# A change to a kernel

A Trainium2 kernel in raw Bass. Each change is traced through the code before it is run; then its result is given, and at the end why.

## The inputs

The reference program's inputs, by name, type and shape:

~~~text
L0_attn_x: float32 [16, 256, 128]
L0_attn_ddlerp_w: float32 [128, 128]
L0_attn_mix_r: float32 [128]
L0_attn_mix_k: float32 [128]
L0_attn_mix_v: float32 [128]
L0_attn_mix_g: float32 [128]
L0_attn_mix_w: float32 [128]
L0_attn_r_w: float32 [128, 128]
L0_attn_k_w: float32 [128, 128]
L0_attn_v_w: float32 [128, 128]
L0_attn_g_w: float32 [128, 128]
L0_attn_w_w: float32 [128, 128]
L0_attn_out_w: float32 [128, 128]
L0_attn_gn_weight: float32 [128]
L0_attn_gn_bias: float32 [128]
L0_ffn_w_gate: float32 [352, 128]
L0_ffn_w_up: float32 [352, 128]
L0_ffn_w_down: float32 [128, 352]
L0_c: float32 [16, 128]
L0_wmod: float32 [128, 768]
L1_attn_W_in: float32 [128, 512]
L1_attn_b_in: float32 [512]
L1_attn_conv_w: float32 [256, 1, 4]
L1_attn_conv_b: float32 [256]
L1_attn_W_bc: float32 [256, 512]
L1_attn_b_bc: float32 [512]
L1_attn_log_decay: float32 [256]
L1_attn_W_out: float32 [256, 128]
L1_attn_b_out: float32 [128]
L1_ffn_gate_w: float32 [128, 32]
L1_ffn_shared_gate_w: float32 [128, 256]
L1_ffn_shared_up_w: float32 [128, 256]
L1_ffn_shared_down_w: float32 [256, 128]
L1_ffn_routed_gate_w: float32 [32, 128, 256]
L1_ffn_routed_up_w: float32 [32, 128, 256]
L1_ffn_routed_down_w: float32 [32, 256, 128]
L1_c: float32 [16, 128]
L1_wmod: float32 [128, 768]
~~~

## The kernel

This version passes the check below. Parts that the changes do not touch are left out, as marked.

~~~python
from contextlib import ExitStack, contextmanager
import concourse.bass as bass
from concourse import mybir
F32 = mybir.dt.float32
I32 = mybir.dt.int32
U32 = mybir.dt.uint32
BF16 = mybir.dt.bfloat16
F32R = mybir.dt.float32r
ALU = mybir.AluOpType
ACT = mybir.ActivationFunctionType
AX = mybir.AxisListType
P = 128
B, T, D = 16, 256, 128
NTOK = B * T
BLK = 512
SEQS = BLK // T
TILES = BLK // P
NB = NTOK // BLK
# ... lines 19 to 26 left out
QBLK = 16
FF = 352
FFC = [(0, 128), (128, 128), (256, 96)]
ROUND = 1.5 * 2.0 ** 22
EXPONENT = 0x7F800000
SIXTH = float.fromhex("0x1.555558p-3")
DI = 256
CONV = 4
E = 32
FI = 256
NSLOT = NTILE + E
SA, CA, GA, SB_, CB, GB = range(6)
MAGIC = 2.0 ** 23
def blocks(eng, body, n=NB):
    with eng.Fori(0, n // 2 - 1) as i:
        for u in (0, 1):
            body(i * 2 + u, u, i, True)
# ... lines 44 to 56 stand in the diff
    load(1, 1)
    with sp.Fori(0, n // 2 - 1) as i:
        for u in (0, 1):
            used(i * 2 + u)
            load(i * 2 + (u + 2), u)
def blk(j):
    return bass.ds(j * BLK, BLK)
# ... lines 64 to 66 left out
    def sem(name):
        taken.append(nc.alloc_semaphore(name=prefix + name))
        return taken[-1]
# ... lines 70 to 72 left out
class Chain:
    def __init__(self, eng, sem):
        self.eng, self.sem, self.n = eng, sem, 0
    def link(self, ins):
        ins.then_inc(self.sem, 1)
        self.n += 1
        self.eng.wait_ge(self.sem, self.n)
def seqs(ap):
    return ap.rearrange("p (s t) -> p s t", s=SEQS)
class Norm:
    def __init__(self, nc, sb, sem, name, bank, mod, shift, scale, source_tokens):
# ... lines 84 to 100 left out
    def setup_pool(self, pool):
        pool.memset(self.half[:], -0.5).then_inc(self.s_half, 1)
        pool.wait_ge(self.s_half, 1)
    def setup_act(self, act):
        act.sem_inc(self.s_h, 1)
    def dve_stats(self, dve, j, u):
        for k in range(TILES):
            last = dve.bn_stats(self.stats[:, u, k, :], self.tokens(u, k))
        last.then_inc(self.s_stats, 1)
        dve.wait_ge(self.s_stats, j + 1)
        dve.sem_inc(self.s_seen, 1)
        for k in range(TILES):
            last = dve.bn_aggr(self.mv[:, u, k, :], self.stats[:, u, k, :])
        last.then_inc(self.s_mean, 1)
        dve.wait_ge(self.s_mean, j + 1)
        dve.tensor_scalar(self.ve[:, u, :], self.mv[:, u, :, 1], LN_EPS, None, ALU.add).then_inc(self.s_ve, 1)
    def pool_rstd(self, pool, j, u):
        pool.wait_ge(self.s_ve, j + 1)
        pool.tensor_tensor(self.rstd[:, u, :], self.ve[:, u, :], self.half[:], ALU.pow).then_inc(self.s_rstd, 1)
    def dve_normalise(self, dve, j, u):
        dve.wait_ge(self.s_rstd, j + 1)
        for k in range(TILES):
            last = dve.tensor_scalar(self.xhat[:, u, k * P:(k + 1) * P], self.tokens(u, k),
                                     self.mv[:, u, k, 0:1], self.rstd[:, u, k:k + 1],
                                     ALU.subtract, ALU.mult)
        last.then_inc(self.s_xhat, 1)
    def pe_turn(self, pe, ident, j, u):
        pe.wait_ge(self.s_xhat, j + 1)
        pe.wait_ge(self.s_h, j + 1)
        for k in range(TILES):
            last = pe.transpose(self.bank[:, k * P:(k + 1) * P], self.xhat[:, u, k * P:(k + 1) * P], ident[:])
        last.then_inc(self.s_turned, 1)
    def act_modulate(self, act, j, u, out):
        act.wait_ge(self.s_turned, j + 1)
        for s in range(SEQS):
            col = j * SEQS + s
            last = act.activation(out(s), self.bank[:, s * T:(s + 1) * T], ACT.Identity,
                                  bias=self.mod[:, self.shift, bass.ds(col, 1)],
                                  scale=self.mod[:, self.scale, bass.ds(col, 1)])
# ... lines 140 to 164 stand in the diff
def setup(nc, a, k, bank, empty, sorted_rows):
    with ExitStack() as ctx:
        sb = lambda n, s, dt=F32: ctx.enter_context(nc.sbuf_tensor("s0_" + n, s, dt))
        sem = ctx.enter_context(phase_semaphores(nc, "s0_"))
        raw = sb("raw", [P, 7, P])
        NQ = 6 * P + FF
        ffraw = sb("ffraw", [P, NQ])
        ffq = sb("ffq", [P, NQ])
        qt = quant_buffers(sb, "q", NQ)
# ... lines 174 to 185 left out
        s_clear, s_pool, s_dve, s_ident = sem("ffn_cleared"), sem("pool_steps"), sem("dve_steps"), sem("ident_made")
        s_silu, s_condp, s_condT, s_modp = sem("silu_cond"), sem("cond_turned"), sem("condT_ready"), sem("mod_ready")
        s_rawp, s_ffq, s_ffp, s_act = sem("raw_turned"), sem("ffn_quantised"), sem("ffn_turned"), sem("act_steps")
        s_const, s_adec = sem("constants_made"), sem("decay_ready")
        with nc.Block() as block:
            @block.sync
            def _(sp):
# ... lines 193 to 197 left out
                for m, name in enumerate(("gate", "up")):
# ... lines 199 to 202 left out
                    sp.dma_start(ffraw[0:FF - 2 * P, o + 2 * P:o + 3 * P], w[2 * P:FF, :]).then_inc(s_ff, 16)
                sp.dma_start(ffraw[:, 6 * P:NQ], a["L0_ffn_w_down"]).then_inc(s_ff, 16)
# ... lines 205 to 209 left out
            def _(pool):
# ... lines 211 to 221 left out
                c.link(pool.affine_select(out=k["before"][:], in_=k["before"][:], compare_op=ALU.is_gt, fill=0.0,
                                          base=0, pattern=[[1, P]], channel_multiplier=-1))
# ... lines 224 to 227 left out
                pool.wait_ge(s_dve, 1)
# ... lines 229 to 231 left out
            def _(act):
# ... lines 233 to 238 left out
                with nc.allow_non_contiguous_dma(reason="vectors of one value per partition"):
                    for dst, src in loads:
                        act.dma_start(dst, src).then_inc(s_vec, 16)
# ... lines 242 to 252 left out
                act.activation(k["w0"][:, 0:4, :], bank[0][:].rearrange("p (m e) -> p m e", e=P), ACT.Copy)
                act.activation(k["w0"][:, 4:7, :], bank[1][:, 0:3 * P].rearrange("p (m e) -> p m e", e=P), ACT.Copy)
                act.wait_ge(s_ffp, 9)
                act.activation(k["gu0"][:, 0:FF], bank[4][:, 0:FF], ACT.Copy)
                act.activation(k["gu0"][:, FF:2 * FF], bank[5][:, 0:FF], ACT.Copy)
                act.activation(k["d0"][:, 0:2, :], bank[6][:, 0:2 * P].rearrange("p (m e) -> p m e", e=P), ACT.Copy)
                act.activation(k["d0"][0:96, 2, :], bank[6][0:96, 2 * P:3 * P], ACT.Copy)
# ... lines 260 to 262 left out
                act.wait_ge(s_zero, 16)
            @block.vector
            def _(dve):
                c = Chain(dve, s_dve)
                dve.memset(ffraw[:], 0.0).then_inc(s_clear, 1)
                c.link(dve.memset(empty, 0.0))
# ... lines 269 to 276 stand in the diff
                    c.link(dve.tensor_copy(mod[:], bank[3][:, layer * 6 * B:(layer + 1) * 6 * B].rearrange("p (m b) -> p m b", m=6)))
                    for n, (scale, gate) in enumerate(((CA, GA), (CB, GB))):
                        c.link(dve.tensor_scalar(mod[:, scale, :], mod[:, scale, :], 1.0, None, ALU.add))
                        c.link(dve.scalar_tensor_tensor(out=mag[:, layer, n, :], in0=mod[:, gate, :], scalar=-1.0,
                                                        in1=mod[:, gate, :], op0=ALU.mult, op1=ALU.max))
                        c.link(dve.tensor_scalar(mag[:, layer, n, :], mag[:, layer, n, :], 0.25, None, ALU.max))
                        c.link(dve.tensor_scalar(mod[:, gate, :], mod[:, gate, :], 0.0, 2.0, ALU.is_ge, ALU.mult))
                        c.link(dve.scalar_tensor_tensor(out=mod[:, gate, :], in0=mod[:, gate, :], scalar=-1.0,
                                                        in1=mag[:, layer, n, :], op0=ALU.add, op1=ALU.mult))
                dve.wait_ge(s_ident, 1)
                dve.wait_ge(s_const, 1)
                c.link(dve.tensor_reduce(e8[:], k["ident"][:].rearrange("p (h v) -> p v h", v=DH), AX.X, ALU.add))
# ... lines 289 to 291 left out
                c.link(dve.tensor_tensor(k["centre"][:], k["ident"][:], k["mean"][:], ALU.subtract))
# ... lines 293 to 305 left out
            def _(pe):
                pe.wait_ge(s_ident, 1)
                pe.wait_ge(s_silu, 1)
                pe.transpose(bank[2][:, 0:2 * B], conds[:], k["ident"][0:2 * B, 0:2 * B]).then_inc(s_condp, 1)
# ... lines 310 to 317 left out
                for m in range(7):
                    pe.transpose(bank[m // 4][:, (m % 4) * P:(m % 4 + 1) * P], raw[:, m, :], k["ident"][:]).then_inc(s_rawp, 1)
                pe.wait_ge(s_ffq, 1)
                for m in range(2):
                    for n, (o, w) in enumerate(FFC):
                        pe.transpose(bank[4 + m][:, o:o + w], ffq[0:w, (3 * m + n) * P:(3 * m + n + 1) * P],
                                     k["ident"][0:w, 0:w]).then_inc(s_ffp, 1)
                for n, (o, w) in enumerate(FFC):
                    pe.transpose(bank[6][0:w, n * P:(n + 1) * P], ffq[:, 6 * P + o:6 * P + o + w], k["ident"][:]).then_inc(s_ffp, 1)
def attention0_in(nc, a, k, bank, out):
# ... lines 328 to 330 left out
    with ExitStack() as ctx:
        sb = lambda n, s, dt=F32: ctx.enter_context(nc.sbuf_tensor("s1_" + n, s, dt))
        sem = ctx.enter_context(phase_semaphores(nc, "s1_"))
        x = sb("x", [P, 2, TILES, D])
        hp = sb("hp", [P, 2, SEQS, T + 1])
        th, dd, diff, pp, qq, d2, sg, sw = (sb(n, [P, BLK]) for n in ("th", "dd", "diff", "pp", "qq", "d2", "sg", "sw"))
        mixed = sb("mixed", [P, n5, BLK])
        decay0 = sb("decay0", [P, 1])
        norm = Norm(nc, sb, sem, "n", bank[0], k["mod"][0], SA, CA, lambda u, t: x[:, u, t, :])
        s_x = [sem("x_loaded0"), sem("x_loaded1")]
        s_pad, s_ddp, s_tanh, s_dd = sem("pads_zeroed"), sem("ddlerp_product"), sem("tanh_ready"), sem("dd_ready")
        s_diff, s_p, s_q, s_d2, s_mix = (sem(n) for n in ("diff_ready", "pp_ready", "qq_ready", "d2_ready", "mix_ready"))
# ... lines 343 to 346 left out
        before = lambda u: hp[:, u, :, 0:T]
        bias = k["vec"]
        with nc.Block() as block:
            @block.sync
            def _(sp):
                load_pairs(sp, lambda j, u: sp.dma_start(x[:, u], xv[:, bass.ds(j * TILES, TILES), :]).then_inc(s_x[u], 16),
                           lambda j: sp.wait_ge(norm.s_xhat, j + 1))
            @block.gpsimd
            def _(pool):
                pool.sem_inc(s_dec, 1)
# ... lines 357 to 359 left out
                def body(j, u, i, more):
                    if more:
                        norm.pool_rstd(pool, j + 1, 1 - u)
                    pool.wait_ge(s_p, j + 1)
                    pool.tensor_tensor(seqs(qq[:]), before(u), seqs(pp[:]), ALU.add).then_inc(s_q, 1)
                    pool.wait_ge(s_sw, j + 1)
                    pool.tensor_tensor(out[WW][:, blk(j)], sw[:], decay0[:].to_broadcast([P, BLK]), ALU.mult).then_inc(s_dec, 1)
                blocks(pool, body)
                pool.wait_ge(s_dec, NB + 1)
                pool.memset(out[WW][:].rearrange("p (b t) -> p b t", b=B)[:, :, 0:1], 0.0)
            @block.vector
            def _(dve):
                dve.memset(hp[:, :, :, 0:1], 0.0).then_inc(s_pad, 1)
                dve.sem_inc(s_gate, 1)
# ... lines 374 to 377 left out
                def body(j, u, i, more):
                    norm.h_ready(dve, j)
                    dve.tensor_tensor(seqs(diff[:]), now(u), before(u), ALU.subtract).then_inc(s_diff, 1)
# ... lines 381 to 389 left out
                    dve.tensor_tensor(d2[:], diff[:], pp[:], ALU.subtract).then_inc(s_d2, 1)
                    dve.wait_ge(s_d2, j + 1)
                    dve.wait_ge(s_q, j + 1)
                    for n, (what, _) in enumerate(order):
                        col = (0, 1, 2, 3, 4)[what]
                        dve.scalar_tensor_tensor(out=mixed[:, n, :], in0=d2[:], scalar=bias[:, col:col + 1], in1=qq[:],
                                                 op0=ALU.mult, op1=ALU.add).then_inc(s_mix, 1)
# ... lines 397 to 444 left out
def attention0_out(nc, a, k, bank, inp, X):
    RR, KK, VV, GG, WW = range(5)
    with ExitStack() as ctx:
        sb = lambda n, s, dt=F32: ctx.enter_context(nc.sbuf_tensor("s2_" + n, s, dt))
        sem = ctx.enter_context(phase_semaphores(nc, "s2_"))
# ... lines 450 to 467 left out
        with nc.Block() as block:
# ... lines 469 to 473 left out
            def _(pool):
# ... lines 475 to 491 left out
                def main(j, u, i, more, behind):
                    if more:
                        lower_parts(j + 1, 1 - u)
                    add_pair(j, 0)
                    if behind:
                        newton(j - 1)
                    for q in range(1, NPAIR):
                        add_pair(j, q)
# ... lines 500 to 502 left out
            def _(pe):
# ... lines 504 to 537 left out
                def main(j, u, i, more, behind):
# ... lines 539 to 569 left out
            def _(dve):
                dve.sem_inc(s_kv, 2)
                dve.sem_inc(s_st, 2)
                dve.sem_inc(s_prod, 2)
                dve.sem_inc(s_pair, NPAIR)
                dve.sem_inc(s_t1, 2)
                dve.sem_inc(s_X, 1)
# ... lines 577 to 600 left out
                def tail_gate(j):
                    dve.wait_ge(s_t1, j + 3)
                    dve.scalar_tensor_tensor(out=y[:], in0=t1[:], scalar=k["vec"][:, 6:7], in1=inp[GG][:, blk(j)],
                                             op0=ALU.add, op1=ALU.mult).then_inc(s_y, 1)
# ... lines 605 to 613 left out
                def main(j, u, i, more, behind):
# ... lines 615 to 642 left out
            def _(act):
                act.sem_inc(s_xT, 1)
                act.sem_inc(s_rstd, 1)
                act.preload_act_table_set("natural_log_exp_and_others")
                act.wait_ge(s_eps, 1)
                def tail(j, u, i):
# ... lines 649 to 662 left out
                    act.activation(xT[:], bank[XB][:], ACT.Copy).then_inc(s_xT, 1)
                blocks(act, lambda j, u, i, more: tail(j, u, i))
class BlockNorm:
    def __init__(self, nc, sb, sem, k, X, turned, bank, mod, shift, scale):
        self.k, self.X, self.turned = k, X, turned
        self.xs = sb("xs", [P, 2, BLK])
        self.s_x = [sem("x_copied0"), sem("x_copied1")]
        self.s_xt = sem("x_turned")
        self.norm = Norm(nc, sb, sem, "n", bank, mod, shift, scale, lambda u, t: turned[:, t * P:(t + 1) * P])
    def sp_copies(self, sp):
        load_pairs(sp, lambda j, u: sp.dma_start(self.xs[:, u, :], self.X[:, blk(j)]).then_inc(self.s_x[u], 16),
                   lambda j: sp.wait_ge(self.s_xt, j + 1))
    def pe_turn_x(self, pe, j, u, i):
        pe.wait_ge(self.s_x[u], (i + 1) * 16)
        for t in range(TILES):
            last = pe.transpose(self.turned[:, t * P:(t + 1) * P], self.xs[:, u, t * P:(t + 1) * P], self.k["ident"][:])
        last.then_inc(self.s_xt, 1)
    def dve_stats(self, dve, j, u):
        dve.wait_ge(self.s_xt, j + 1)
        self.norm.dve_stats(dve, j, u)
    def pool(self, pool):
        self.norm.setup_pool(pool)
        self.norm.pool_rstd(pool, 0, 0)
        blocks(pool, lambda j, u, i, more: self.norm.pool_rstd(pool, j + 1, 1 - u) if more else None)
def mlp0(nc, a, k, bank, X, experts):
    with ExitStack() as ctx:
        sb = lambda n, s, dt=F32: ctx.enter_context(nc.sbuf_tensor("s3_" + n, s, dt))
# ... lines 690 to 713 stand in the diff
                    norm.h_ready(pe, j)
                    pe.wait_ge(s_hqT, j + 1)
                    for t in range(nt):
                        last = pe.transpose(H[:, t * P:(t + 1) * P], h[:, t * P:(t + 1) * P], k["ident"][:])
                    last.then_inc(s_ht, 1)
                def turn_hq(j):
                    pe.wait_ge(s_hq, j + 1)
                    for t in range(nt):
                        last = pe.transpose(H[:, t * P:(t + 1) * P], hq[:, t * P:(t + 1) * P], k["ident"][:])
                    last.then_inc(s_hqt, 1)
                def gate_up(j):
                    pe.wait_ge(s_hqT, j + 2)
                    pe.wait_ge(s_hidT, j * 3 + 3)
                    for t in range(nt):
                        pe.wait_ge(s_hid, j * nt + t + 1)
# ... lines 729 to 782 stand in the diff
                        last = dve.scalar_tensor_tensor(out=xb, in0=DOWN[:, s * T:(s + 1) * T],
# ... lines 784 to 790 stand in the diff
                    act.dma_start(experts[:, :, o:o + w], a[f"L1_ffn_routed_{name}_w"].rearrange("e p i -> p e i")).then_inc(s_w, 16)
                for c in range(2):
                    act.dma_start(experts[:, :, 2 * FI + c * D:2 * FI + (c + 1) * D],
# ... lines 794 to 821 stand in the diff
        sb = lambda n, s, dt=F32: ctx.enter_context(nc.sbuf_tensor("s4_" + n, s, dt))
        sem = ctx.enter_context(phase_semaphores(nc, "s4_"))
        bn = BlockNorm(nc, sb, sem, k, X, bank[0], bank[1], k["mod"][1], SA, CA)
        norm = bn.norm
        h = sb("h", [P, BLK])
        pad = CONV - 1
        ups = sb("ups", [P, 2, SEQS, pad + T])
        th = sb("th", [P, 2, 2, BLK])
        cv, us, bs, st, yc = (sb(n, [P, 2, BLK]) for n in ("cv", "us", "bs", "st", "yc"))
        r = sb("r", [P, BLK])
        s_pad, s_in, s_u, s_th, s_cv, s_conv, s_us = (sem(n) for n in (
            "pads_zeroed", "in_product", "u_ready", "gate_ready", "conv_steps", "conv_done", "us_ready"))
        s_bc, s_b, s_st, s_yc, s_y, s_out, s_r, s_X = (sem(n) for n in (
            "bc_product", "b_ready", "state_ready", "yc_ready", "y_ready", "out_product", "r_ready", "residual_done"))
        B_, C_, U_, G_, OUT = (bank[6], bank[7]), (bank[2], bank[3]), (bank[4], bank[5]), (bank[6], bank[7]), bank[2]
        with nc.Block() as block:
# ... lines 838 to 844 left out
            def _(pe):
# ... lines 846 to 862 left out
                def w_out(j):
# ... lines 864 to 866 left out
                    mm.then_inc(s_out, 1)
# ... lines 868 to 870 left out
                def body(j, u, i, more):
                    if more:
                        bn.pe_turn_x(pe, j + 1, 1 - u, i + u)
                    w_bc(j)
                    if more:
                        norm.pe_turn(pe, k["ident"], j + 1, 1 - u)
                        pe.wait_ge(s_b, j * 2 + 2)
                        w_in(j + 1)
                    w_out(j)
                blocks(pe, body)
            @block.vector
            def _(dve):
                dve.memset(ups[:, :, :, 0:pad], 0.0).then_inc(s_pad, 1)
                dve.sem_inc(s_conv, 1)
                def conv(j):
                    for c in range(2):
                        dve.wait_ge(s_u, j * 2 + c + 3)
                        cc = seqs(cv[:, c, :])
                        for n in range(CONV):
                            src = ups[:, c, :, pad - n:pad - n + T]
                            w = k["conv_w"][:, c, pad - n:pad - n + 1]
                            if n == 0:
                                ins = dve.tensor_scalar(cc, src, w, None, ALU.mult)
                            else:
                                dve.wait_ge(s_cv, j * (2 * pad) + (c * pad + n))
                                ins = dve.scalar_tensor_tensor(out=cc, in0=src, scalar=w, in1=cc, op0=ALU.mult, op1=ALU.add)
                            if n < pad:
                                ins.then_inc(s_cv, 1)
                            else:
                                ins.then_inc(s_conv, 1)
# ... lines 901 to 903 left out
                def body(j, u, i, more):
                    if more:
                        bn.dve_stats(dve, j + 1, 1 - u)
                    for c in range(2):
                        dve.wait_ge(s_b, j * 2 + c + 1)
                        dve.tensor_tensor_scan(st[:, c, :], k["decay1"][:, c, :], bs[:, c, :], 0.0, ALU.mult, ALU.add).then_inc(s_st, 1)
                    if more:
                        norm.dve_normalise(dve, j + 1, 1 - u)
                    for c in range(2):
                        dve.wait_ge(s_st, j * 2 + c + 1)
                        dve.wait_ge(s_bc, j * 4 + c + 3)
                        dve.scalar_tensor_tensor(out=yc[:, c, :], in0=C_[c][:], scalar=k["b_bc"][:, 2 + c:3 + c], in1=st[:, c, :],
                                                 op0=ALU.add, op1=ALU.mult).then_inc(s_yc, 1)
                    for c in range(2):
                        dve.wait_ge(s_yc, j * 2 + c + 1)
                        dve.scalar_tensor_tensor(out=yc[:, c, :], in0=th[:, u, c, :], scalar=1.0, in1=yc[:, c, :],
                                                 op0=ALU.add, op1=ALU.mult).then_inc(s_y, 1)
# ... lines 921 to 923 left out
                    dve.tensor_tensor(X[:, blk(j)], r[:], X[:, blk(j)], ALU.add).then_inc(s_X, 1)
                blocks(dve, body)
            @block.scalar
            def _(act):
                norm.setup_act(act)
                act.sem_inc(s_u, 2)
                act.sem_inc(s_th, 2)
                act.sem_inc(s_r, 1)
# ... lines 932 to 942 left out
                def silu(j):
                    for c in range(2):
                        act.wait_ge(s_conv, j * 2 + c + 2)
                        act.activation(us[:, c, :], cv[:, c, :], ACT.Silu, bias=k["conv_b"][:, c:c + 1]).then_inc(s_us, 1)
# ... lines 947 to 963 left out
def experts_in(nc, k, bank, X, logits, rows, xtok):
    with ExitStack() as ctx:
        sb = lambda n, s, dt=F32: ctx.enter_context(nc.sbuf_tensor("s5_" + n, s, dt))
        sem = ctx.enter_context(phase_semaphores(nc, "s5_"))
        bn = BlockNorm(nc, sb, sem, k, X, bank[0], bank[1], k["mod"][1], SB_, CB)
        norm = bn.norm
        h = sb("h", [P, 2, BLK])
        mx, tmx, score = (sb(n, [P, TILES]) for n in ("mx", "tmx", "score"))
        s_ht, s_lg, s_mx, s_lc, s_tmx, s_score, s_rows, s_xk, s_hk = (sem(n) for n in (
            "h_turned", "logit_product", "max_ready", "logits_kept", "tanh_ready", "score_ready", "rows_ready",
            "x_kept", "h_kept"))
        H, LG = bank[2:4], bank[4]
        with nc.Block() as block:
# ... lines 977 to 985 left out
                def body(j, u, i, more):
                    if more:
                        norm.pool_rstd(pool, j + 1, 1 - u)
                    pool.wait_ge(norm.s_h, j + 2)
                    pool.tensor_copy(X[:, blk(j)], h[:, u, :]).then_inc(s_hk, 1)
# ... lines 991 to 1008 left out
                def body(j, u, i, more):
                    if more:
                        turn_x(j + 1, 1 - u, i + u)
                    heads(j, u)
                    if more:
                        norm.pe_turn(pe, k["ident"], j + 1, 1 - u)
# ... lines 1015 to 1034 left out
            def _(act):
# ... lines 1036 to 1044 left out
                def modulate(j, u):
                    norm.act_modulate(act, j, u, lambda s: h[:, u, s * T:(s + 1) * T])
# ... lines 1047 to 1062 left out
def route(nc, k, bank, X, xtok, gate, logits, rows, slot, tile_expert, sorted_rows):
    n = NTILE * E
    with ExitStack() as ctx:
        sb = lambda m, s, dt=F32: ctx.enter_context(nc.sbuf_tensor("s6_" + m, s, dt))
        sem = ctx.enter_context(phase_semaphores(nc, "s6_"))
# ... lines 1068 to 1072 left out
        nt, end, start = sb("nt", [P, E]), sb("end", [P, E]), sb("start", [P, E])
        te = sb("te", [1, NSLOT])
        diag = sb("diag", [P, 4, D])
        sg, hid = sb("sg", [P, 2, BLK]), sb("hid", [P, 2, 2, BLK])
        past = hid[0:1].rearrange("p u m (s e) -> p (u m s) e", e=E)
        s_dve, s_hot, s_pe, s_slot, s_sc = (sem(m) for m in ("dve_steps", "hot_ready", "counted", "slots_ready", "scattered"))
        s_diag, s_gp, s_gate = (sem(m) for m in ("diagonals_ready", "gate_product", "gate_ready"))
        s_sh, s_sg, s_hid, s_down, s_scaled, s_sum = (sem(m) for m in (
# ... lines 1081 to 1086 left out
        with nc.Block() as block:
            @block.vector
            def _(dve):
# ... lines 1090 to 1098 left out
                c.link(dve.tensor_copy(beforeb[:], k["before"][:]))
# ... lines 1100 to 1117 left out
                def hidden(j, u):
                    for m in range(2):
                        dve.wait_ge(s_sg, j * 2 + m + 1)
                        dve.tensor_tensor(hid[:, u, m, :], GU[2 * m + 1][:], sg[:, m, :], ALU.mult).then_inc(s_hid, 1)
                hidden(0, 0)
                dve.wait_ge(s_gate, B // 4)
                def body(j, u, i, more):
                    if more:
                        hidden(j + 1, 1 - u)
                    dve.wait_ge(s_down, j + 1)
                    g = gate[:, bass.ds(j * SEQS, SEQS), :].unsqueeze(2).to_broadcast([P, SEQS, TILES // SEQS, D])
                    d4 = DN[u][:].rearrange("p (s t d) -> p s t d", s=SEQS, d=D)
                    s4 = diag[:].rearrange("p (s t) d -> p s t d", s=SEQS)
                    dve.wait_ge(s_sum, j + 1)
                    dve.tensor_tensor(s4, d4, g, ALU.mult).then_inc(s_scaled, 1)
                    dve.wait_ge(s_scaled, j + 3)
                    dve.tensor_tensor(xtok[:, blk(j)], xtok[:, blk(j)], diag[:].rearrange("p c d -> p (c d)"), ALU.add).then_inc(s_sum, 1)
# ... lines 1135 to 1141 left out
            def _(pe):
# ... lines 1143 to 1152 left out
                def gate_up(j):
                    for m in range(2):
                        pe.wait_ge(s_hid, j * 2 + m + 1)
                        for part in range(2):
                            o = part * FI + m * P
                            mm = pe.matmul(GU[2 * m + part][:], k["sh_gu"][:, o:o + P], X[:, blk(j)], start=True, stop=True)
                        mm.then_inc(s_sh, 1)
                gate_up(0)
                pe.wait_ge(s_slot, 1)
                def body(j, u, i, more):
                    if more:
                        gate_up(j + 1)
                    pe.wait_ge(s_hid, j * 2 + 4)
                    pe.wait_ge(s_scaled, j + 1)
                    for t in range(TILES):
                        for m in range(2):
                            mm = pe.matmul(DN[u][:, t * D:(t + 1) * D], hid[:, u, m, t * P:(t + 1) * P], k["sh_d"][:, m, :],
                                           start=(m == 0), stop=(m == 1))
                    mm.then_inc(s_down, 1)
# ... lines 1172 to 1178 left out
                def body(j, u, i, more):
                    for m in range(2):
                        act.wait_ge(s_sh, j * 2 + m + 1)
                        act.wait_ge(s_hid, j * 2 + m + 1)
                        act.activation(sg[:, m, :], GU[2 * m][:], ACT.Silu).then_inc(s_sg, 1)
# ... lines 1184 to 1190 left out
                    pool.tensor_tensor(diag[:], k["ident"][:].unsqueeze(1).to_broadcast([P, 4, D]),
                                       k["mod"][1][:, GB, q * 4:(q + 1) * 4].unsqueeze(2).to_broadcast([P, 4, D]), ALU.mult)\
# ... lines 1193 to 1198 left out
def experts_run(nc, k, bank, experts, tile_expert, sorted_rows, routed_rows):
    ew = 2 * FI + 2 * D
    GROUP, BODY, RING = 4, 8, 4
    with ExitStack() as ctx:
        sb = lambda m, s, dt=F32: ctx.enter_context(nc.sbuf_tensor("s7_" + m, s, dt))
        sem = ctx.enter_context(phase_semaphores(nc, "s7_"))
# ... lines 1205 to 1207 left out
        sg, hid, hT = (sb(m, [P, 2, FI]) for m in ("sg", "hid", "hT"))
        s_x = [sem("x_loaded0"), sem("x_loaded1")]
        s_sc = [sem(f"scattered{r}") for r in range(RING)]
        s_xt, s_xT, s_gu, s_sg, s_hid, s_ht, s_hT, s_dn, s_ok, s_tok, s_go, s_turned = (sem(m) for m in (
# ... lines 1212 to 1214 left out
        def tiles(eng, step):
# ... lines 1216 to 1224 left out
        with nc.Block() as block:
# ... lines 1226 to 1235 left out
            def _(pe):
# ... lines 1237 to 1242 left out
                def gate_up(n, u, e):
                    pe.wait_ge(s_xT, n + 3)
                    pe.wait_ge(s_hid, n + 1)
                    pe.matmul(GU[u][:], xT[:, u, :], experts[:, bass.ds(e * ew, 2 * FI)], start=True, stop=True).then_inc(s_gu, 1)
# ... lines 1247 to 1252 left out
                def down(n, u, e):
                    pe.wait_ge(s_hT, n + 3)
                    pe.wait_ge(s_ok, n + 1)
                    for c in range(2):
                        mm = pe.matmul(DN[u][:, 0:D], hT[:, u, c * P:(c + 1) * P], experts[:, bass.ds(e * ew + (2 * FI + c * D), D)],
                                       start=(c == 0), stop=(c == 1))
                    mm.then_inc(s_dn, 1)
                experts_of = {}
                def step(n, s, q):
# ... lines 1262 to 1274 left out
            def _(act):
# ... lines 1276 to 1281 left out
                def silu(n, u):
                    act.wait_ge(s_gu, n + 1)
                    act.wait_ge(s_hid, n + 1)
                    act.activation(sg[:, u, :], GU[u][:, 0:FI], ACT.Silu).then_inc(s_sg, 1)
# ... lines 1286 to 1290 left out
                def step(n, s, q):
                    if inside(n, s, 1):
                        keep_x(n + 1, (s + 1) % 2)
                    if inside(n, s, -3):
                        keep_o(n - 3, (s - 3) % BODY, q + (s - 3) // BODY)
                    if inside(n, s, 0):
                        silu(n, s % 2)
# ... lines 1298 to 1300 left out
            def _(dve):
# ... lines 1302 to 1310 left out
                def step(n, s, q):
                    if inside(n, s, 0) and s % GROUP == 0:
                        keep_tokens(n, s, q)
                    if inside(n, s, -2):
                        dve.wait_ge(s_ht, n - 1)
                        dve.tensor_copy(hT[:, s % 2, :], HT[s % 2][:, 0:FI]).then_inc(s_hT, 1)
                    if inside(n, s, 0):
                        dve.wait_ge(s_sg, n + 1)
                        dve.tensor_tensor(hid[:, s % 2, :], GU[s % 2][:, FI:2 * FI], sg[:, s % 2, :], ALU.mult).then_inc(s_hid, 1)
# ... lines 1320 to 1331 left out
def finish(nc, xtok, gate, routed_rows, out):
    with ExitStack() as ctx:
        sb = lambda m, s, dt=F32: ctx.enter_context(nc.sbuf_tensor("s8_" + m, s, dt))
        sem = ctx.enter_context(phase_semaphores(nc, "s8_"))
# ... lines 1336 to 1340 left out
        tiles = lambda x: x.rearrange("p (t d) -> p t d", d=D)
# ... lines 1342 to 1349 left out
                def body(j, u, i, more):
                    g = gate[:, bass.ds(j * SEQS, SEQS), :].unsqueeze(2).to_broadcast([P, SEQS, TILES // SEQS, D])
                    four = lambda x: x.rearrange("p (s t d) -> p s t d", s=SEQS, d=D)
                    dve.wait_ge(s_y[u], i * 16 + 16)
                    dve.wait_ge(s_st[u], i * 16 + 16)
                    dve.tensor_tensor(four(o[:, u, :]), four(y[:, u, :]), g, ALU.mult).then_inc(s_ys, 1)
                    dve.wait_ge(s_ys, j + 1)
                    dve.tensor_tensor(o[:, u, :], o[:, u, :], xtok[:, blk(j)], ALU.add).then_inc(s_o, 1)
# ... lines 1358 to 1362 left out
                def body(j, u, i, more):
                    act.wait_ge(s_o, j + 1)
                    act.dma_start(ov[:, bass.ds(j * TILES, TILES), :], tiles(o[:, u, :])).then_inc(s_st[u], 16)
# ... lines 1366 to 1368 left out
def program(nc, a, out, sorted_rows, routed_rows):
    with ExitStack() as ctx:
        def sb(name, shape, dt=F32):
            return ctx.enter_context(nc.sbuf_tensor(name, shape, dt))
        bank = [ctx.enter_context(nc.psum_tensor(f"bank{i}", [P, 512], F32)) for i in range(8)]
        k = {
            "ident": sb("ident", [P, P]), "before": sb("before", [P, P]), "ones": sb("ones", [P, P]),
# ... lines 1376 to 1382 left out
        X = sb("X", [P, NTOK])
# ... lines 1384 to 1428 left out
~~~

## The check

Each version is built for the chip and then run in the instruction-level simulator with its race detector on. The run must end, and the outputs must be finite and agree with the reference within bounds. A version can fail by a data race, a semaphore race, a deadlock, NaN or inf, wrong values, a read of memory that it has not written, or a refusal by the build. The simulator fills memory that was never written with NaN and refuses most reads of bytes that still belong to an earlier tile. The race detector takes semaphore waits and drains, with what follows from them, as order. Queue order serves between TensorE's matmuls and transposes, except in the row-tile case below; on another engine it does not order a compute instruction's write after an earlier compute instruction's read, whatever the distance. It also counts as data races, when nothing orders them, two engines on one PSUM bank and 32-partition quadrant, reads included; two matmuls from different row tiles of one tiling mode into one bank and quadrant; and two Pool instructions in which different Q7 cores both read or both write the same 16 partitions, the cores being counted from each operand's start partition. A wait on an engine's compute instruction covers its earlier compute instructions. Most reads of SBUF or PSUM bytes last written under another tensor's name are refused, padding included.

## Change 1, to the kernel above

~~~diff
--- before.py
+++ after.py
@@ -44,13 +44,13 @@
     body(n - 2, 0, n // 2 - 1, True)
     body(n - 1, 1, n // 2 - 1, False)
 def lagged(eng, main, tail):
-    main(0, 0, 0, True, 0)
-    main(1, 1, 0, True, 1)
+    main(0, 0, 0, 2, 0)
+    main(1, 1, 0, 2, 1)
     with eng.Fori(0, NB // 2 - 2) as i:
-        main(i * 2 + 2, 0, i + 1, True, 2)
-        main(i * 2 + 3, 1, i + 1, True, 2)
-    main(NB - 2, 0, NB // 2 - 1, True, 2)
-    main(NB - 1, 1, NB // 2 - 1, False, 2)
+        main(i * 2 + 2, 0, i + 1, 2, 2)
+        main(i * 2 + 3, 1, i + 1, 2, 2)
+    main(NB - 2, 0, NB // 2 - 1, 1, 2)
+    main(NB - 1, 1, NB // 2 - 1, 0, 2)
     tail(NB - 1, 1, NB // 2 - 1)
 def load_pairs(sp, load, used, n=NB):
     load(0, 0)
@@ -140,25 +140,43 @@
         last.then_inc(self.s_h, 1)
     def h_ready(self, eng, j):
         eng.wait_ge(self.s_h, j + 2)
-def quantise(dve, chain_sem, base, src, out, n, tmp, s_out):
-    nb = n // QBLK
-    am, sc, inv = tmp["am"][:, 0:nb], tmp["sc"][:, 0:nb], tmp["inv"][:, 0:nb]
-    xn, ex = tmp["xn"][:, 0:n], tmp["ex"][:, 0:n]
-    b3 = lambda a: a.rearrange("p (b k) -> p b k", k=QBLK)
-    over = lambda a: a.unsqueeze(2).to_broadcast([P, nb, QBLK])
-    def step(k, ins):
-        ins.then_inc(chain_sem, 1)
-        dve.wait_ge(chain_sem, base + k)
-    step(1, dve.tensor_reduce(am, b3(src), AX.X, ALU.max, apply_absolute_value=True))
-    step(2, dve.tensor_scalar(sc, am, SIXTH, 1e-12, ALU.mult, ALU.max))
-    step(3, dve.reciprocal(inv, sc))
-    step(4, dve.tensor_tensor(b3(xn), b3(src), over(inv), ALU.mult))
-    step(5, dve.tensor_scalar(ex.bitcast(I32), xn.bitcast(I32), EXPONENT, None, ALU.bitwise_and))
-    step(6, dve.tensor_scalar(ex, ex, 1.0, ROUND, ALU.max, ALU.mult))
-    step(7, dve.tensor_tensor(xn, xn, ex, ALU.add))
-    step(8, dve.tensor_tensor(xn, xn, ex, ALU.subtract))
-    dve.tensor_tensor(b3(out), b3(xn), over(sc), ALU.mult).then_inc(s_out, 1)
-QSTEPS = 8
+class Quantise:
+    SCALES, SPACING, ROUNDED, ALL = 1, 1, 2, 7
+    def __init__(self, tmp, n, out):
+        nb = n // QBLK
+        self.am, self.sc, self.inv = tmp["am"][:, 0:nb], tmp["sc"][:, 0:nb], tmp["inv"][:, 0:nb]
+        self.xn, self.ex, self.out = tmp["xn"][:, 0:n], tmp["ex"][:, 0:n], out
+        self.by_block = lambda a: a.rearrange("p (b k) -> p b k", k=QBLK)
+        self.over = lambda a: a.unsqueeze(2).to_broadcast([P, nb, QBLK])
+    def largest(self, dve, src, s_done, start=0, width=None):
+        width = width or src.shape[-1]
+        am = self.am[:, start // QBLK:(start + width) // QBLK]
+        dve.tensor_reduce(am, self.by_block(src), AX.X, ALU.max, apply_absolute_value=True).then_inc(s_done, 1)
+    def scales(self, dve, chain, base, s_done):
+        dve.tensor_scalar(self.sc, self.am, SIXTH, 1e-12, ALU.mult, ALU.max).then_inc(chain, 1)
+        dve.wait_ge(chain, base + 1)
+        dve.reciprocal(self.inv, self.sc).then_inc(s_done, 1)
+    def divide(self, eng, src, s_done):
+        eng.tensor_tensor(self.by_block(self.xn), self.by_block(src), self.over(self.inv), ALU.mult).then_inc(s_done, 1)
+    def spacing(self, dve, chain, base, s_done):
+        dve.tensor_scalar(self.ex.bitcast(I32), self.xn.bitcast(I32), EXPONENT, None, ALU.bitwise_and).then_inc(chain, 1)
+        dve.wait_ge(chain, base + 1)
+        dve.tensor_scalar(self.ex, self.ex, 1.0, ROUND, ALU.max, ALU.mult).then_inc(s_done, 1)
+    def rounded(self, eng, chain, base, s_done, between=None):
+        eng.tensor_tensor(self.xn, self.xn, self.ex, ALU.add).then_inc(chain, 1)
+        if between is not None:
+            between()
+        eng.wait_ge(chain, base + 1)
+        eng.tensor_tensor(self.xn, self.xn, self.ex, ALU.subtract).then_inc(chain, 1)
+        eng.wait_ge(chain, base + 2)
+        eng.tensor_tensor(self.by_block(self.out), self.by_block(self.xn), self.over(self.sc), ALU.mult).then_inc(s_done, 1)
+    def behind_scales(self, dve, src, chain, base, s_done, between=None):
+        dve.wait_ge(chain, base + 2)
+        self.divide(dve, src, chain)
+        dve.wait_ge(chain, base + 3)
+        self.spacing(dve, chain, base + 3, chain)
+        dve.wait_ge(chain, base + 5)
+        self.rounded(dve, chain, base + 5, s_done, between)
 def quant_buffers(sb, name, n):
     return {"am": sb(name + "_am", [P, n // QBLK]), "sc": sb(name + "_sc", [P, n // QBLK]),
             "inv": sb(name + "_inv", [P, n // QBLK]), "xn": sb(name + "_xn", [P, n]), "ex": sb(name + "_ex", [P, n])}
@@ -269,8 +287,13 @@
                 dve.wait_ge(s_condp, 1)
                 dve.tensor_copy(condT[:], bank[2][:, 0:2 * B]).then_inc(s_condT, 1)
                 dve.wait_ge(s_ff, 16 * 5)
-                quantise(dve, s_dve, c.n, ffraw[:], ffq[:], NQ, qt, s_ffq)
-                c.n += QSTEPS
+                q = Quantise(qt, NQ, ffq[:])
+                q.largest(dve, ffraw[:], s_dve)
+                c.n += 1
+                dve.wait_ge(s_dve, c.n)
+                q.scales(dve, s_dve, c.n, s_dve)
+                q.behind_scales(dve, ffraw[:], s_dve, c.n, s_ffq)
+                c.n += q.ALL
                 dve.wait_ge(s_modp, 12)
                 for layer in range(2):
                     mod = k["mod"][layer]
@@ -690,24 +713,43 @@
         sem = ctx.enter_context(phase_semaphores(nc, "s3_"))
         bn = BlockNorm(nc, sb, sem, k, X, bank[0], bank[1], k["mod"][0], SB_, CB)
         norm = bn.norm
-        h, hq, hqT = (sb(n, [P, BLK]) for n in ("h", "hq", "hqT"))
+        h, ht, hq, hqT = (sb(n, [P, BLK]) for n in ("h", "ht", "hq", "hqT"))
         sg = sb("sg", [P, 2, FF])
         hid, hidq = sb("hid", [P, TILES * FF]), sb("hidq", [P, TILES * FF])
         hidT = sb("hidT", [P, 3, BLK])
-        qt = quant_buffers(sb, "q", TILES * FF)
+        quant_h = Quantise(quant_buffers(sb, "qh", BLK), BLK, hq[:])
+        quant_hid = Quantise(quant_buffers(sb, "q", TILES * FF), TILES * FF, hidq[:])
         s_w = sem("experts_loaded")
-        s_ht, s_q, s_hq, s_hqt, s_hqT = (sem(n) for n in ("h_turned", "quant_steps", "h_quantised", "hq_turned", "hqT_ready"))
-        s_gu, s_sg, s_hid, s_hidq = (sem(n) for n in ("gate_up", "silu_ready", "hidden_ready", "hidden_quantised"))
+        s_ht, s_htok, s_hmax, s_hscale, s_hdiv, s_hspace, s_hsteps, s_hround, s_hq, s_hqt, s_hqT = (sem(n) for n in (
+            "h_turned", "turned_h_kept", "h_largest", "h_scales_ready", "h_divided", "h_spacing_ready", "h_steps", "h_rounding", "h_quantised", "hq_turned",
+            "hqT_ready"))
+        s_gu, s_sg, s_hid, s_max, s_steps, s_hidq = (sem(n) for n in (
+            "gate_up", "silu_ready", "hidden_ready", "hidden_largest", "quant_steps", "hidden_quantised"))
         s_hidt, s_hidT, s_down, s_X = (sem(n) for n in ("hidden_turned", "hiddenT_ready", "down_product", "residual_done"))
         H, G, U, TURN, DOWN = bank[2], (bank[3], bank[4]), (bank[5], bank[6]), (bank[3], bank[4], bank[5]), bank[7]
         nt = TILES
+        hsteps = Quantise.SCALES + Quantise.SPACING
         with nc.Block() as block:
             @block.sync
             def _(sp):
                 bn.sp_copies(sp)
             @block.gpsimd
             def _(pool):
-                bn.pool(pool)
+                norm.setup_pool(pool)
+                def values(j):
+                    pool.wait_ge(s_hscale, j + 1)
+                    quant_h.divide(pool, ht[:], s_hdiv)
+                    pool.wait_ge(s_hspace, j + 1)
+                    quant_h.rounded(pool, s_hround, j * Quantise.ROUNDED, s_hq)
+                norm.pool_rstd(pool, 0, 0)
+                norm.pool_rstd(pool, 1, 1)
+                values(0)
+                def main(j, u, i, more, behind):
+                    if more == 2:
+                        norm.pool_rstd(pool, j + 2, u)
+                    if more:
+                        values(j + 1)
+                lagged(pool, main, lambda j, u, i: None)
             @block.tensor
             def _(pe):
                 def turn_h(j):
@@ -729,54 +771,61 @@
                         x = hqT[:, t * P:(t + 1) * P]
                         pe.matmul(G[t % 2][:, 0:FF], x, k["gu0"][:, 0:FF], start=True, stop=True)
                         pe.matmul(U[t % 2][:, 0:FF], x, k["gu0"][:, FF:2 * FF], start=True, stop=True).then_inc(s_gu, 1)
-                def down(j):
+                def down(j, tiles):
                     pe.wait_ge(s_hidq, j + 1)
+                    pe.wait_ge(s_hid, tiles)
                     for c, (o, w) in enumerate(FFC):
                         for t in range(nt):
                             last = pe.transpose(TURN[c][0:w, t * P:(t + 1) * P], hidq[:, t * FF + o:t * FF + o + w], k["ident"][:])
                         last.then_inc(s_hidt, 1)
                     pe.wait_ge(s_X, j + 1)
                     for c, (o, w) in enumerate(FFC):
-                        pe.wait_ge(s_hidT, j * 3 + c + 4)
+                        pe.wait_ge(s_hidT, j * 3 + c + 7)
                         mm = pe.matmul(DOWN[:], k["d0"][0:w, c, :], hidT[0:w, c, :], start=(c == 0), stop=(c == 2))
                     mm.then_inc(s_down, 1)
                 bn.pe_turn_x(pe, 0, 0, 0)
                 norm.pe_turn(pe, k["ident"], 0, 0)
                 turn_h(0)
+                bn.pe_turn_x(pe, 1, 1, 0)
+                norm.pe_turn(pe, k["ident"], 1, 1)
                 turn_hq(0)
-                def body(j, u, i, more):
-                    if more:
-                        bn.pe_turn_x(pe, j + 1, 1 - u, i + u)
-                    gate_up(j)
-                    if more:
-                        norm.pe_turn(pe, k["ident"], j + 1, 1 - u)
+                gate_up(0)
+                def main(j, u, i, more, behind):
+                    if more == 2:
+                        bn.pe_turn_x(pe, j + 2, u, i + 1)
+                    if more:
                         turn_h(j + 1)
-                    down(j)
+                    if behind:
+                        down(j - 1, j * nt + nt + 2)
+                    if more == 2:
+                        norm.pe_turn(pe, k["ident"], j + 2, u)
                     if more:
                         turn_hq(j + 1)
-                blocks(pe, body)
+                        gate_up(j + 1)
+                lagged(pe, main, lambda j, u, i: down(j, j * nt + nt + 2))
             @block.vector
             def _(dve):
                 dve.sem_inc(s_hid, 2)
                 dve.sem_inc(s_X, 1)
-                def quant_h(j, base):
-                    dve.wait_ge(s_ht, j + 1)
-                    quantise(dve, s_q, base, H[:], hq[:], BLK, qt, s_hq)
-                bn.dve_stats(dve, 0, 0)
-                norm.dve_normalise(dve, 0, 0)
-                quant_h(0, 0)
-                def body(j, u, i, more):
-                    if more:
-                        bn.dve_stats(dve, j + 1, 1 - u)
-                    for t in range(nt):
-                        dve.wait_ge(s_sg, j * nt + t + 1)
-                        dve.tensor_tensor(hid[:, t * FF:(t + 1) * FF], U[t % 2][:, 0:FF], sg[:, t % 2, :], ALU.mult).then_inc(s_hid, 1)
-                    if more:
-                        norm.dve_normalise(dve, j + 1, 1 - u)
-                    dve.wait_ge(s_hid, j * nt + nt + 2)
-                    quantise(dve, s_q, j * (2 * QSTEPS) + QSTEPS, hid[:], hidq[:], nt * FF, qt, s_hidq)
-                    if more:
-                        quant_h(j + 1, j * (2 * QSTEPS) + 2 * QSTEPS)
+                def h_scales(j):
+                    dve.wait_ge(s_htok, j + 1)
+                    quant_h.largest(dve, ht[:], s_hmax)
+                    dve.wait_ge(s_hmax, j + 1)
+                    quant_h.scales(dve, s_hsteps, j * hsteps, s_hscale)
+                def h_spacing(j):
+                    dve.wait_ge(s_hdiv, j + 1)
+                    quant_h.spacing(dve, s_hsteps, j * hsteps + Quantise.SCALES, s_hspace)
+                def hidden(j, behind=False):
+                    for t in range(nt + 1):
+                        if t < nt:
+                            dve.wait_ge(s_sg, j * nt + t + 1)
+                            dve.tensor_tensor(hid[:, t * FF:(t + 1) * FF], U[t % 2][:, 0:FF], sg[:, t % 2, :], ALU.mult).then_inc(s_hid, 1)
+                        if t == 0 and behind:
+                            residual(j - 2)
+                        if t > 0:
+                            dve.wait_ge(s_hid, j * nt + t + 2)
+                            quant_hid.largest(dve, hid[:, (t - 1) * FF:t * FF], s_max, start=(t - 1) * FF)
+                def residual(j):
                     dve.wait_ge(s_down, j + 1)
                     for s in range(SEQS):
                         xb = X[:, bass.ds(j * BLK + s * T, T)]
@@ -784,7 +833,33 @@
                                                         scalar=k["mod"][0][:, GB, bass.ds(j * SEQS + s, 1)], in1=xb,
                                                         op0=ALU.mult, op1=ALU.add)
                     last.then_inc(s_X, 1)
-                blocks(dve, body)
+                bn.dve_stats(dve, 0, 0)
+                norm.dve_normalise(dve, 0, 0)
+                bn.dve_stats(dve, 1, 1)
+                norm.dve_normalise(dve, 1, 1)
+                h_scales(0)
+                h_spacing(0)
+                hidden(0)
+                def main(j, u, i, more, behind):
+                    if more:
+                        h_scales(j + 1)
+                    if more == 2:
+                        bn.dve_stats(dve, j + 2, u)
+                    dve.wait_ge(s_max, j * nt + nt)
+                    base = j * Quantise.ALL
+                    quant_hid.scales(dve, s_steps, base, s_steps)
+                    if more == 2:
+                        norm.dve_normalise(dve, j + 2, u)
+                    if more:
+                        h_spacing(j + 1)
+                    if behind:
+                        dve.wait_ge(s_hidt, j * 3)
+                    quant_hid.behind_scales(dve, hid[:], s_steps, base, s_hidq)
+                    if more:
+                        hidden(j + 1, behind)
+                    elif behind:
+                        residual(j - 1)
+                lagged(dve, main, lambda j, u, i: residual(j))
             @block.scalar
             def _(act):
                 for name, o, w in (("gate", 0, FI), ("up", FI, FI)):
@@ -794,28 +869,41 @@
                                   a["L1_ffn_routed_down_w"][:, c * P:(c + 1) * P, :].rearrange("e p n -> p e n")).then_inc(s_w, 16)
                 norm.setup_act(act)
                 act.sem_inc(s_hqT, 1)
-                act.sem_inc(s_hidT, 3)
+                act.sem_inc(s_hidT, 6)
                 act.preload_act_table(ACT.Silu)
-                def stage1(j, u):
+                def modulate(j, u):
                     norm.act_modulate(act, j, u, lambda s: h[:, s * T:(s + 1) * T])
                 def copy_hq(j):
                     act.wait_ge(s_hqt, j + 1)
                     act.activation(hqT[:], H[:], ACT.Copy).then_inc(s_hqT, 1)
-                stage1(0, 0)
-                copy_hq(0)
-                def body(j, u, i, more):
+                def keep_turned(j):
+                    act.wait_ge(s_ht, j + 1)
+                    act.activation(ht[:], H[:], ACT.Copy).then_inc(s_htok, 1)
+                def silu(j):
                     for t in range(nt):
                         act.wait_ge(s_gu, j * nt + t + 1)
                         act.wait_ge(s_hid, j * nt + t + 1)
                         act.activation(sg[:, t % 2, :], G[t % 2][:, 0:FF], ACT.Silu).then_inc(s_sg, 1)
-                    if more:
-                        stage1(j + 1, 1 - u)
+                def copy_hidden(j):
                     for c, (o, w) in enumerate(FFC):
                         act.wait_ge(s_hidt, j * 3 + c + 1)
                         act.activation(hidT[0:w, c, :], TURN[c][0:w, :], ACT.Copy).then_inc(s_hidT, 1)
+                modulate(0, 0)
+                keep_turned(0)
+                modulate(1, 1)
+                copy_hq(0)
+                silu(0)
+                def main(j, u, i, more, behind):
+                    if more:
+                        keep_turned(j + 1)
+                    if behind:
+                        copy_hidden(j - 1)
+                    if more == 2:
+                        modulate(j + 2, u)
                     if more:
                         copy_hq(j + 1)
-                blocks(act, body)
+                        silu(j + 1)
+                lagged(act, main, lambda j, u, i: copy_hidden(j))
                 act.wait_ge(s_w, 64)
 def attention1(nc, k, bank, X):
     with ExitStack() as ctx:
~~~

### Trace

1. Hunks in order.
   - `lagged`: `more` becomes 2, 1 or 0. Attention0_out also uses it.
   - `quantise` becomes class `Quantise` with counts SCALES 1, SPACING 1, ROUNDED 2, ALL 7.
   - `setup`: the ffraw quantisation goes through the class on `s_dve`.
   - `mlp0` allocation: new `ht`, new `qh` scratch, new semaphores.
   - Pool takes divide and rounding of h. PE, DVE and ACT run two blocks ahead in the norm and one behind in `down`. `s_hidT` starts at 6.

2. `lagged`: NB = 4096/512 = 8. Blocks 0 and 1 are peeled, Fori i = 0..1 gives 2..5, then 6 (more 1) and 7 (more 0). With more == 2 the last j is 5, so j+2 = 7, in range. The printed attention0_out bodies test only `if more:`, for which 2 and 1 act as True. Its other lines are left out.

3. `setup` counts, with n = c.n after `largest`. `scales` makes n+1 and, by the reciprocal, n+2. `behind_scales` waits n+2; divide gives n+3; spacing gives n+4 and n+5; rounding gives n+6 and n+7; the last product increments `s_ffq`. That is ALL = 7, plus the 1 before it: 8, as QSTEPS was. Every consumer waits for its producer. Width: `src.shape[-1]` = 1120, 70 blocks.

4. h scratch counts. `h_scales(j)`: base 2j, wait 2j+1. `h_spacing(j)`: base 2j+1, wait 2j+2. Pool `s_hround`: base 2j, waits 2j+1 and 2j+2. For j = 0, 3, 7 these equal the increments made. Each counter has a single incrementing engine.

5. Is the h path ordered across engines? `keep_turned(j)` waits `s_ht` j+1 and copies H to ht; DVE waits `s_htok`; Pool divide waits `s_hscale` and reads ht and inv; DVE spacing waits `s_hdiv`; Pool rounding waits `s_hspace`. Reads after writes hold, and Pool's own xn is covered through `s_hspace`, whose producer waited for the divide.

6. Reuse of ht, sc, inv, xn, ex and hq for j+1: `turn_hq(j)` waits `s_hq` j+1, so all Pool work on j is over. `turn_h(j+1)` follows it on PE, and `keep_turned(j+1)` waits for that. Everything for j+1 descends from that copy. hq is rewritten only after `turn_hq(j)`, by the same chain. DVE's am is read by a product that it waits for before the next `largest`.

7. H bank: `turn_h(j+1)` waits `s_hqT` j+2, which is `copy_hq(j)` with the seed 1. `turn_hq(j)` writes H after `keep_turned(j)`, ordered through htok, hscale and hq. hqT is rewritten after `s_hqt`, and `turn_hq(j+1)` follows `gate_up(j)` on PE. Tile h: `modulate(j+2)` runs after ACT waited `s_ht` j+2, so `turn_h(j+1)` has read it.

8. The norm two ahead: might bank[0] be overwritten while DVE reads it? `pe_turn_x(j+2)` follows `pe_turn(j+1)`, which waited `s_xhat` j+2, so DVE's normalise(j+1) is done. In the prologue turn_x(1) follows pe_turn(0), likewise. xhat[u] for j+2 is written after DVE waited `s_xt` j+3, a PE instruction later than pe_turn(j+1). mv and stats of that slot are covered by the same wait, since pe_turn had waited for xhat. rstd[u] is rewritten after `s_ve` j+3, issued on DVE after normalise(j+1). bank[1]: `pe_turn(j+2)` waits `s_h` j+3, which is modulate(j+1).

9. The copies: `pe_turn_x(pe, j + 2, u, i + 1)` waits `s_x[u]` (i+2)*16. For j = 2, i = 1: block 4 is the third load of slot 0, 48. Right. The load of block j+2 waits `s_xt` j+1, and the previous load of that slot was consumed by then.

10. gate_up against TURN, banks 3, 4, 5. gate_up(j) comes after down(j-2); copies of blocks 0..j-2 give 6 + 3(j-1) = 3j+3, exactly the wait. At j = 0 and 1 the seed 6 satisfies 3 and 6. In `down(j)`, j*3+c+7 = 6 + 3j + c + 1. Right. down(j-1) overwrites G and U of block j: it waits `s_hid` 4j+6, which is seed 2 plus 4(j+1) tiles, so hidden(j), and the silu before it, has read both. The tail for 7 waits 34 = 2 + 32.

11. G, U and sg inside a block: gate_up tile t waits `s_hid` 4j+t+1, that is two tiles back. silu uses the same value for sg. Different banks alternate, so no bank is shared by two engines at once.

12. DVE hidden: after tile t is issued, `s_hid` j*nt+t+2 covers tile t-1, and `largest` reads that. Start 352(t-1), 22 scales per tile, four tiles giving 88. `s_max` 4j+4 matches. `s_steps` base 7j, seven per block. hid is rewritten by hidden(j+1) after the divide was waited for at base+3. sc and xn are rewritten by j+1 after the waits on hidden(j+1)'s own tiles, later DVE instructions than the last product of j. A wait on an engine's compute instruction covers its earlier compute instructions.

13. hidq: the last product of block j follows `dve.wait_ge(s_hidt, j * 3)`, all transposes through down(j-1). hidT: copy_hidden(j) waits for transposes issued after down(j-1)'s matmuls.

14. residual placement. main(1) calls hidden(2, 1), residual(0); main(6) calls hidden(7), residual(5); main(7) takes `elif behind`, residual(6); the tail does 7. All eight, once each. down(j) waits `s_X` j+1: seed 1 plus residuals 0..j-1, so bank 7 is free. X block j was copied out by DMA long before, through `s_xt`.

15. Can it deadlock? Prologue: DVE normalise(1) needs turn_x(1), which needs turn_h(0), modulate(0), all free. Pool does rstd(1) before values(0), and DVE scales come after. gate_up(0) tile 2 needs hidden tile 0, which needs silu(0), reached after copy_hq(0), which needs values(0). main(j): DVE's h_scales(j+1) needs keep_turned(j+1), turn_h(j+1), with modulate(j+1) and copy_hq(j) already behind. normalise(j+2) needs Pool's rstd(j+2), placed ahead of values(j+1). DVE's wait 3j needs down(j-1)'s transposes, whose hidq(j-1) and hidden(j) came in the former trip. hidden(j+1) needs gate_up(j+1), after down(j-1), whose `s_X` j needs residual(j-2), done in hidden(j). residual(j-1) inside hidden(j+1) needs down(j-1), already issued. No cycle at j = 0, 3, 6 or 7.

16. Legality and space. Pool operands ht, xn, ex, sc, hq are all SBUF; the Trainium skill's PSUM page bars Pool from PSUM, and the copy into ht answers that. All start at partition 0, so Q7 cores agree. Space: growth is 2048 + 4096 + 384 = 6528 bytes per partition. The permanent tensors are partly left out, so no total can be formed. The phase has about 35 semaphores, under the 256 on the core, of which some are reserved.

17. Weighing: no count or order fails. The riskiest new accesses are the transposes of down(j-1) into banks that gate_up(j) filled, closed by `pe.wait_ge(s_hid, tiles)`, and the Pool rewrite of the h scratch, closed through `s_htok`. The unseen remainder is SBUF space and hidden lines of `lagged`'s other user. The forecast is that the version passes.

Verdict before the run: it passes the check (chance of passing: 85 in 100).

### Result

The version passed the check.

## Why change 1 passed

A near version failed with a data race:

~~~text
RaceCondition: Single-core race (core 0)
READ(s3_q_sc) without proper synchronization with prior op WRITE(s3_q_sc) which is DVE instruction #558, but this READ is only synchronized with DVE instructions through #556.
Prior Instruction I-3318 : DVE TensorScalarPtr wait:S[s3_hidden_largest]>=8 out=[dt.float32@s3_q_sc_set:[[88, 128], [1, 88]]] in=[dt.float32@s3_q_am_set:[[88, 128], [1, 88]], 0.1666666865348816, 0.000000000001] op0=AluOpType.mult reverse0=False op1=AluOpType.max reverse1=False apply_transpose=False is_tensor_scalar_addr=False is_scalar_tensor_tensor=False is_tensor_tensor_scan=False negate_second_output=False  update:S[s3_quant_steps]++1
[cut]
~~~

From that version to this one:

~~~diff
--- before.py
+++ after.py
@@ -847,5 +847,5 @@
                         bn.dve_stats(dve, j + 2, u)
                     dve.wait_ge(s_max, j * nt + nt)
-                    base = j * (Quantise.ALL - 1)
+                    base = j * Quantise.ALL
                     quant_hid.scales(dve, s_steps, base, s_steps)
                     if more == 2:
~~~

The most fragile place is the count that `s_steps` carries across blocks. Per block, `scales` adds 2, `divide` 1, `spacing` 2 and `rounded` 2 before its last product signals `s_hidq`: 7 in all. Each wait inside a block is `base` plus a local count, so only `base = j * Quantise.ALL`, 7j, makes `dve.wait_ge(chain, base + 1)` in `scales` mean the write of `sc` just issued.

The near version had `j * (Quantise.ALL - 1)`. At j = 0 both bases are 0. At j = 1 its base is 6, so the wait asks for 7, which block 0 alone has reached, while the new write of `sc` makes 8. The message fits: the prior write of `s3_q_sc` waits `S[s3_hidden_largest]>=8`, which is `j * nt + nt` at j = 1, and updates `s3_quant_steps`. The reader is not printed; likely it is `reciprocal(self.inv, self.sc)`, synchronised only through #556 where #558 was needed.

The deciding rule comes from the message, that a read needs the write it depends on covered, and from the code's counts. The Trainium skill's Vector engine page agrees that the pipeline drain does not make a same-engine read after write safe. The near version on a chip: not run.

The trace in hindsight. The forecast was right. Step 12 decided it: "`s_steps` base 7j, seven per block", resting on step 3's count of `ALL = 7`. The near version breaks exactly that product. Step 17 ranked the transposes into banks 3, 4 and 5 and Pool's rewrite of the h scratch as riskiest; both are closed as it says, though the near fault lay in the block base.

Recounted: 6528 bytes of growth, `s_hid` 4j+6 and 34 at the tail, `s_hidT` 3j+3, residuals 0 to 7 once each. Step 2 rested on left-out lines of attention0_out and step 16 on left-out tensors; the pass settles both for this build and the simulator.

To carry over. When a step counter is carried across loop trips by a base of j times a constant, count the increments one trip really makes and test the first wait of trip 1, since trip 0 passes with any constant.
